# A change to a kernel

A Trainium2 kernel in raw Bass. Each change is traced through the code before it is run; then its result is given, and at the end why.

## The inputs

From the reference program:

~~~python
kernel_name = 'mk_adj_resnorm_d1_adj_r2_04494c'
_drawn_inputs = setup_inputs
def setup_inputs(seed: int=0):
    np.random.seed(seed)
    _w = jnp.asarray
    def _rec_inputs():
        import jax
        import jax.numpy as jnp
        _gk = jax.random.key(seed)
        x = -0.001003 + 1 * jax.random.normal(jax.random.fold_in(_gk, 1), (4096, 128), jnp.float32)
        _a = jax.random.bernoulli(jax.random.fold_in(_gk, 2), 0.00390625, (4096, 4096))
        adj = _a.astype(jnp.int32)
        return (x, adj)
    x, adj = _rec_inputs()
    def _L0_gnn_setup():
        import jax, jax.numpy as jnp
        import numpy as np
        IN_FEATURES = 128
        OUT_FEATURES = 128
        N_HEADS = 4
        N_HIDDEN = OUT_FEATURES // N_HEADS
        N_NODES = 3072
        SLOPE = 0.01
        MASK_VAL = -9000000000000000.0
        key = jax.random.key(seed)
        k1, k2, k3, k4 = jax.random.split(key, 4)
        h = jax.random.normal(k1, (N_NODES, IN_FEATURES), dtype=jnp.float32)
        adj_mat = jax.random.randint(k2, (N_NODES, N_NODES), 0, 2, dtype=jnp.int32)
        W = jax.random.normal(k3, (IN_FEATURES, N_HIDDEN * N_HEADS), dtype=jnp.float32) * (1.414 * np.sqrt(2.0 / (IN_FEATURES + N_HIDDEN * N_HEADS)))
        a = jax.random.normal(k4, (N_HEADS, 2 * N_HIDDEN, 1), dtype=jnp.float32) * (1.414 * np.sqrt(2.0 / (2 * N_HIDDEN + 1)))
        return {'h': h, 'adj_mat': adj_mat, 'W': W, 'a': a}
    _L0_gnn_all = _L0_gnn_setup()
    _L0_gnn_in = {k: v for k, v in _L0_gnn_all.items() if k in ('W', 'a')}
    del _L0_gnn_all
    return {'x': x, 'adj': adj, 'L0_gnn_W': _L0_gnn_in['W'], 'L0_gnn_a': _L0_gnn_in['a']}
def setup_inputs(seed=0):
    import zlib
    import numpy as np
    out = dict(_drawn_inputs(seed))
    spreads = {}
    factors = {}
    for name, (base, spread) in spreads.items():
        noise = np.random.default_rng([zlib.crc32(name.encode()), seed]).standard_normal(out[name].shape)
        drawn = base * np.exp(spread * noise) if base else spread * noise
        out[name] = jnp.asarray(drawn.astype(out[name].dtype))
    for name, factor in factors.items():
        out[name] = (out[name] * factor).astype(out[name].dtype)
    return out
~~~

## The kernel

This version passes the check below.

~~~python
import concourse.bass as bass
from concourse import mybir
from contextlib import ExitStack
def graph_attention_residual_norm(
    nc: bass.Bass,
    x: bass.AP,
    adj: bass.AP,
    W: bass.AP,
    a: bass.AP,
    score_rows: bass.AP,
    out: bass.AP,
):
    fp32 = mybir.dt.float32
    bf16 = mybir.dt.bfloat16
    fp8 = mybir.dt.float8e4
    i32 = mybir.dt.int32
    u32 = mybir.dt.uint32
    u8 = mybir.dt.uint8
    ALU = mybir.AluOpType
    ACT = mybir.ActivationFunctionType
    AX = mybir.AxisListType
    N, F = x.shape
    H = a.shape[0]
    D = F // H
    K = D + 1
    PARTS = 3
    KP = PARTS * K
    P = 128
    R = 2
    B = N // (P * R)
    T = B * R
    GT = 4
    GB = GT // R
    G = T // GT
    CH = 1024
    NCH = N // CH
    NT = CH // P
    HB = B // 2
    HALF = N // 2
    STEPS = 2 * NT
    GROUPS = H * G
    ALLG = NCH * GROUPS
    ACC = 6
    PER = 2
    BANK = 512
    NB_ACC = NT // PER
    READS = NB_ACC // 2
    DVE_TILES = (1, 1, 1, 1, 0)
    BY_MATMUL = (0, 0, 1)
    ACT_STORES = tuple(range(0, STEPS, 2))
    CONVERT_FROM, CONVERT_SPAN = 0, GROUPS - 6
    TURN_LAG = 0
    CONVERT_FROM_0, CONVERT_SPAN_0 = 10, GROUPS - 11
    DVE_STORE_LAG, ACT_STORE_LAG = 4, 6
    JOIN_AT = 2
    FINISH_AT = (4, 6)
    X_AT = 10
    SROW_AFTER = 6
    FIRST_CONVERT = (0, 0, 1, 1, 2, 2, 3, 3)
    FIRST_TURN = (0, 0, 1, 1, 2, 2, 3, 3)
    FIRST_STORE = (2, 2, 3, 3, 4, 4, 5, 5)
    SPLIT_AT = (None, 1, 4, 7)
    SPLIT_DVE_LAG, SPLIT_ACT_LAGS = 2, (5, 7, 8)
    BIG = float(2 ** 60)
    TINY = float(2.0 ** -100)
    EPS = 1e-5
    CSLOTS, ISLOTS, JSLOTS = 4, 3, 3
    EDGE, I_SHIFT = -0.125, 5
    XSUMS = N // BANK
    HALF_STEPS = NT
    PROJ_CONVERT = {2: 1, 8: 2, 13: 3}
    PROJ_TURN = {4: 0, 9: 1, 14: 2}
    PROJ_STORE = {7: 0, 12: 1}
    EARLY = HALF_STEPS
    convert_at, turn_at, store_at = {}, {}, {}
    for k in range(EARLY, STEPS):
        i = k - EARLY
        convert_at.setdefault(FIRST_CONVERT[i], []).append(k)
        turn_at.setdefault(FIRST_TURN[i], []).append(k)
        store_at.setdefault(FIRST_STORE[i], []).append(k)
    for k in range(STEPS, NCH * STEPS):
        c, i = k // STEPS, k % STEPS
        start, span = (CONVERT_FROM_0, CONVERT_SPAN_0) if c == 1 else (CONVERT_FROM, CONVERT_SPAN)
        at = (c - 1) * GROUPS + start + i * span // (STEPS - 1)
        convert_at.setdefault(at, []).append(k)
        turn_at.setdefault(at + TURN_LAG, []).append(k)
        needed = c * GROUPS + (0 if i < HALF_STEPS else G // 2)
        by = (at + ACT_STORE_LAG, needed + 1) if i in ACT_STORES else (at + DVE_STORE_LAG, needed - 1)
        store_at.setdefault(min(by), []).append(k)
    def dve_tiles(g):
        return DVE_TILES[g % len(DVE_TILES)]
    def j_by_matmul(g):
        return bool(BY_MATMUL[g % len(BY_MATMUL)])
    def act_stores(k):
        return k < STEPS or k % STEPS in ACT_STORES
    def stores_before(k, by_act):
        return sum(act_stores(i) == by_act for i in range(k))
    act_before = [0]
    dve_before = [0]
    j_groups = [g for g in range(ALLG) if not j_by_matmul(g)]
    j_before = [0]
    for g in range(ALLG):
        act_before.append(act_before[-1] + GT - dve_tiles(g))
        dve_before.append(dve_before[-1] + dve_tiles(g))
        j_before.append(j_before[-1] + (not j_by_matmul(g)))
    def bank_of(s, j):
        return ((s % H) * NB_ACC + j) % ACC
    def reads_before(s, j):
        had = [(s0, j0) for s0 in range(s) for j0 in range(NB_ACC) if bank_of(s0, j0) == bank_of(s, j)]
        return had[-1][0] * READS + had[-1][1] // 2 + 1 if had else None
    ctx = ExitStack()
    with ctx:
        def sb(name, shape, dt):
            return ctx.enter_context(nc.sbuf_tensor(name, shape, dt))
        def pb(name, shape, dt):
            return ctx.enter_context(nc.psum_tensor(name, shape, dt))
        def sem(name):
            return ctx.enter_context(nc.semaphore(name))
        adj_rows = sb("adj_rows", [P, 2, HALF], i32)
        edge_rows = sb("edge_rows", [P, 2, HALF], fp8)
        edges = sb("edges", [P, 2, G, GB * CH * R], u8)
        above = sb("above", [P, CSLOTS, GB * CH * R], u8)
        ij = sb("ij", [P, ISLOTS + JSLOTS, GB * CH * R], u8)
        imat, jmat = ij[:, 0:ISLOTS, :], ij[:, ISLOTS:, :]
        weights = sb("weights", [P, T + 1, H, 2 * KP], bf16)
        srow = sb("srow", [P, 2, CH], fp32)
        heads = sb("heads", [P, NT, H, K], fp32)
        joined = sb("joined", [P, NT, 2, K], fp32)
        y = sb("y", [P, NT, F], fp32)
        rden = sb("rden", [P, NT, H], fp32)
        stats = sb("stats", [P, NT, 6], fp32)
        moments = sb("moments", [P, NT, 2], fp32)
        rstd = sb("rstd", [P, NT], fp32)
        power = sb("power", [P, NT], fp32)
        ident = sb("ident", [P, P], fp32)
        ident16 = sb("ident16", [P, P], bf16)
        ones = sb("ones", [P, P], bf16)
        onesf = sb("onesf", [H, P], fp32)
        wraw = sb("wraw", [P, F], fp32)
        avec = sb("avec", [P, H, 2, D], fp32)
        wprod = sb("wprod", [P, H, 2, D], fp32)
        wa = sb("wa", [P, 2, H], fp32)
        wx = sb("wx", [P, H * K + H], fp32)
        xsum = sb("xsum", [P, XSUMS], fp32)
        t = sb("t", [P, T, H], fp32)
        tneg = sb("tneg", [P, T, H], fp32)
        tbig = sb("tbig", [P, T, H], fp32)
        eA = sb("eA", [P, T, H], fp32)
        eB = sb("eB", [P, T, H], fp32)
        ab = sb("ab", [P, T, H, 2], fp32)
        tmax = sb("tmax", [P, H], fp32)
        tcol = sb("tcol", [H, 1], fp32)
        tdiag = sb("tdiag", [H, H], fp32)
        tall = sb("tall", [P, H], fp32)
        meanw = sb("meanw", [P, H, K], fp32)
        split = sb("split", [P, T * K], fp32)
        s_all = sb("s_all", [P, H, T], fp32)
        s_turned = sb("s_turned", [H * T, P], fp32)
        early = edges[:, 1, :, :].rearrange("p g c -> p (g c)").bitcast(fp32)
        WIDE = H * K + H
        features = early[:, 0:T * WIDE].rearrange("p (t c) -> p t c", t=T)
        h1 = features[:, :, 0:H * K].rearrange("p t (h k) -> p t h k", h=H)
        unsplit = [early[:, T * WIDE + i * T * K:T * WIDE + (i + 1) * T * K] for i in range(3)] + [split[:, :]]
        xq = above[:, :, :].rearrange("p s c -> p (s c)").bitcast(fp32)[:, 0:T * F].rearrange(
            "p (b r f) -> p b r f", b=B, r=R)
        xT = ij[:, :, :].rearrange("p s c -> p (s c)").bitcast(fp32)[:, 0:T * F]
        def split_a(h):
            return unsplit[h % 2].rearrange("p (t k) -> p t k", k=K)
        def split_b(h):
            return unsplit[2 + h % 2].rearrange("p (t k) -> p t k", k=K)
        def part_of(h, side, part):
            return weights[:, 0:T, h, side * KP + part * K:side * KP + (part + 1) * K]
        acc_all = pb("acc_all", [P, ACC, PER, BANK // PER], fp32)
        acc = acc_all[:, :, :, 0:2 * KP]
        tr = [pb(f"tr{i}", [P, 2 * BANK], bf16) for i in range(2)]
        def columns(i, j):
            first = (i // R) * CH * R + i % R
            if j is None:
                return slice(first, first + CH * R - R + 1, R)
            return slice(first + j * P * R, first + (j + 1) * P * R - R + 1, R)
        def start_bank(u):
            return acc_all[:, u % ACC, :, :].rearrange("p j c -> p (j c)")
        U_XT = 0
        U_PROJ = U_XT + N // BANK
        U_S = U_PROJ + T // 2
        U_MEAN = U_S + 1
        U_TMAX = U_MEAN + 1
        U_TALL = U_TMAX + 1
        U_ALL = U_TALL + 1
        VECTOR_READS = tuple(range(U_PROJ + 1, U_S, 2)) + (U_MEAN, U_TMAX, U_TALL)
        x_in = [sem(f"x_in{i}") for i in range(2)]
        w_in, a_in, y_in = sem("w_in"), sem("a_in"), sem("y_in")
        adj_in = [sem(f"adj_in{i}") for i in range(2)]
        srow_in = [sem(f"srow_in{i}") for i in range(2)]
        s_out, y_out = sem("s_out"), sem("y_out")
        ident_ready, consts_ready = sem("ident_ready"), sem("consts_ready")
        pool_chain = sem("pool_chain")
        dve_chain = sem("dve_chain")
        wx_ready = sem("wx_ready")
        start_filled = sem("start_filled")
        start_read_act = sem("start_read_act")
        start_read_dve = sem("start_read_dve")
        s_ready = sem("s_ready")
        tmax_ready, tdiag_ready = sem("tmax_ready"), sem("tdiag_ready")
        t_ready = sem("t_ready")
        exp_in, exp_done = sem("exp_in"), sem("exp_done")
        a_residual1, a_residual2 = sem("a_residual1"), sem("a_residual2")
        b_product = sem("b_product")
        b_residual1, b_residual2 = sem("b_residual1"), sem("b_residual2")
        b_high = sem("b_high")
        a_middle, b_middle = sem("a_middle"), sem("b_middle")
        a_split, b_split = sem("a_split"), sem("b_split")
        mean_split = sem("mean_split")
        rows_converted = sem("rows_converted")
        words_turned = sem("words_turned")
        stored_act, stored_dve = sem("stored_act"), sem("stored_dve")
        act_above, dve_above = sem("act_above"), sem("dve_above")
        i_ready, j_ready = sem("i_ready"), sem("j_ready")
        group_summed = sem("group_summed")
        sums_read = sem("sums_read")
        rden_ready, added = sem("rden_ready"), sem("added")
        moments_ready, rstd_ready, y_normed = sem("moments_ready"), sem("rstd_ready"), sem("y_normed")
        def store_place(k):
            c, n, half = k // STEPS, k % NT, k // NT % 2
            blocks = edges[:, c % 2, :, :].rearrange("p g (b x) -> p (g b) x", b=GB)
            return blocks[:, half * HB:(half + 1) * HB, n * P * R:(n + 1) * P * R]
        def start_was_read(eng, u):
            by_dve = sum(v <= u for v in VECTOR_READS)
            if u in VECTOR_READS:
                eng.wait_ge(start_read_dve, by_dve)
            else:
                eng.wait_ge(start_read_act, u + 1 - by_dve)
        def heads_are_split(eng):
            eng.wait_ge(exp_in, 2)
            eng.wait_ge(a_split, H)
            eng.wait_ge(b_split, H)
        def was_stored(eng, k):
            eng.wait_ge(stored_act if act_stores(k) else stored_dve, stores_before(k + 1, act_stores(k)))
        block = ctx.enter_context(nc.Block())
        x_tiles = x.rearrange("(b q r) f -> q b (r f)", q=P, r=R)
        x_rows = x.rearrange("(c b q r) f -> c q b r f", c=NCH, q=P, r=R)
        out_rows = out.rearrange("(c b q r) f -> c q b r f", c=NCH, q=P, r=R)
        y_rows = y[:, :, :].rearrange("p (b r) f -> p b r f", r=R)
        adj_tiles = adj.rearrange("(b q r) m -> b r q m", q=P, r=R)
        @block.sync
        def _(sp):
            for i in range(2):
                sp.dma_start(xq[:, i * HB:(i + 1) * HB, :, :].rearrange("p b r f -> p b (r f)"),
                             x_tiles[:, i * HB:(i + 1) * HB, :]).then_inc(x_in[i], 16)
            sp.dma_start(wraw[:, :], W).then_inc(w_in, 16)
            sp.dma_start(avec[:, :, :, :].rearrange("p h k d -> p (h k d)"),
                         a.rearrange("h e o -> (h e o)").partition_broadcast(P)).then_inc(a_in, 16)
            def load_adj(k):
                if k >= 2:
                    sp.wait_ge(rows_converted, k - 1)
                n, half = k // STEPS * NT + k % NT, k // NT % 2
                sp.dma_start(adj_rows[:, k % 2, :],
                             adj_tiles[n // R, n % R, :, half * HALF:(half + 1) * HALF]).then_inc(adj_in[k % 2], 16)
            def load_srow(s):
                c, h = s // H, s % H
                if s >= 2:
                    sp.wait_ge(act_above, act_before[(s - 1) * G])
                    sp.wait_ge(dve_above, dve_before[(s - 1) * G])
                sp.dma_start(srow[:, s % 2, :],
                             score_rows[h, c * CH:(c + 1) * CH].partition_broadcast(P)).then_inc(srow_in[s % 2], 16)
            for k in range(SROW_AFTER):
                load_adj(k)
            sp.wait_ge(s_out, 16)
            load_srow(0)
            load_srow(1)
            for k in range(SROW_AFTER, EARLY + 2):
                load_adj(k)
            sp.dma_start(y_rows, x_rows[0]).then_inc(y_in, 16)
            for g in range(ALLG):
                c, gc, s = g // GROUPS, g % GROUPS, g // G
                if g % G == 0 and s >= 1 and s + 1 < NCH * H:
                    load_srow(s + 1)
                for k in convert_at.get(g, ()):
                    if k + 2 < NCH * STEPS:
                        load_adj(k + 2)
                if gc == X_AT and c:
                    sp.wait_ge(y_normed, c)
                    sp.dma_start(out_rows[c - 1], y_rows).then_inc(y_out, 16)
                    sp.wait_ge(y_out, 16 * c)
                    sp.dma_start(y_rows, x_rows[c]).then_inc(y_in, 16)
            sp.wait_ge(y_normed, NCH)
            sp.dma_start(out_rows[NCH - 1], y_rows).then_inc(y_out, 16)
            sp.wait_ge(y_out, 16 * NCH)
        @block.gpsimd
        def _(pool):
            made = [0]
            def link(ins):
                made[0] += 1
                ins.then_inc(pool_chain, 1)
                pool.wait_ge(pool_chain, made[0])
            link(pool.memset(ident[:, :], 0.0))
            pool.affine_select(out=ident[:, :], in_=ident[:, :], compare_op=ALU.not_equal, fill=1.0,
                               base=0, pattern=[[-1, P]], channel_multiplier=1).then_inc(ident_ready, 1)
            pool.wait_ge(ident_ready, 1)
            link(pool.tensor_copy(ident16[:, :], ident[:, :]))
            link(pool.memset(ones[:, :], 1.0))
            link(pool.memset(power[:, :], -0.5))
            link(pool.memset(meanw[:, :, :], 0.0))
            pool.memset(onesf[:, :], 1.0).then_inc(consts_ready, 1)
            pool.wait_ge(exp_done, 2)
            link(pool.tensor_scalar(eB[:, :, :], eB[:, :, :], -1.0, 0.0, ALU.mult, ALU.add))
            for h in range(H):
                if h >= 2:
                    pool.wait_ge(b_split, h - 1)
                pool.tensor_tensor(split_b(h), h1[:, :, h, :],
                                   eB[:, :, h:h + 1].broadcast_to([P, T, K]), ALU.mult).then_inc(b_product, 1)
                for part in range(2):
                    pool.wait_ge((b_high, b_middle)[part], h + 1)
                    pool.tensor_tensor(split_b(h), split_b(h), part_of(h, 1, part),
                                       ALU.subtract).then_inc((b_residual1, b_residual2)[part], 1)
            for c in range(NCH):
                pool.wait_ge(moments_ready, c + 1)
                link(pool.tensor_scalar(rstd[:, :], moments[:, :, 1], 1.0, EPS, ALU.mult, ALU.add))
                pool.tensor_tensor(rstd[:, :], rstd[:, :], power[:, :], ALU.pow).then_inc(rstd_ready, 1)
        @block.scalar
        def _(act):
            def store_edges(k):
                act.wait_ge(words_turned, k + 1)
                c = k // STEPS
                if c == 1:
                    heads_are_split(act)
                if c >= 2:
                    act.wait_ge(group_summed, (c - 1) * GROUPS)
                act.copy(store_place(k).bitcast(fp32), tr[k % 2][:, :].bitcast(fp32).rearrange("p (b n) -> p b n", b=HB)
                         ).then_inc(stored_act, 1)
            for k in range(N // BANK):
                act.wait_ge(start_filled, U_XT + k + 1)
                nc.scalar.activation(xT[:, k * BANK:(k + 1) * BANK], start_bank(U_XT + k), ACT.Identity,
                                     accum_out=xsum[:, k:k + 1]).then_inc(start_read_act, 1)
            for p in range(T // 2):
                if p % 2 == 0:
                    act.wait_ge(start_filled, U_PROJ + p + 1)
                    act.copy(features[:, 2 * p:2 * p + 2, :].rearrange("p t c -> p (t c)"),
                             start_bank(U_PROJ + p)[:, 0:2 * WIDE]).then_inc(start_read_act, 1)
                if p in PROJ_STORE:
                    store_edges(PROJ_STORE[p])
            act.wait_ge(start_filled, U_S + 1)
            act.copy(s_turned[:, :], start_bank(U_S)[:, 0:P]).then_inc(start_read_act, 1)
            start_was_read(act, U_S)
            act.dma_start(score_rows.rearrange("h (t q) -> (h t) q", q=P), s_turned[:, :]).then_inc(s_out, 16)
            for k in range(len(PROJ_STORE), 4):
                store_edges(k)
            act.wait_ge(exp_in, 1)
            nc.scalar.activation(eA[:, :, :], eA[:, :, :], ACT.Exp).then_inc(exp_done, 1)
            nc.scalar.activation(eB[:, :, :], eB[:, :, :], ACT.Exp, scale=0.01).then_inc(exp_done, 1)
            act.wait_ge(exp_in, 2)
            nc.scalar.activation(ab[:, :, :, :], ab[:, :, :, :], ACT.Exp).then_inc(exp_done, 1)
            def split_head(h, part):
                act.wait_ge((b_product, b_residual1, b_residual2)[part], h + 1)
                act.copy(part_of(h, 1, part), split_b(h)).then_inc((b_high, b_middle, b_split)[part], 1)
                if part < PARTS - 1:
                    act.wait_ge((a_residual1, a_residual2)[part], h + 1)
                    act.copy(part_of(h, 0, part + 1), split_a(h)).then_inc((a_middle, a_split)[part], 1)
            store_edges(4)
            split_head(0, 0)
            store_edges(5)
            split_head(0, 1)
            store_edges(6)
            split_head(0, 2)
            store_edges(7)
            act.wait_ge(t_ready, 1)
            for g in range(ALLG):
                c, gc, h, b, s = g // GROUPS, g % GROUPS, g // G % H, g % G, g // G
                if b == 0:
                    act.wait_ge(srow_in[s % 2], 16 * (s // 2 + 1))
                if g >= CSLOTS:
                    act.wait_ge(i_ready, g - CSLOTS + 1)
                for i in range(GT - dve_tiles(g)):
                    nc.scalar.activation(above[:, g % CSLOTS, columns(i, None)], srow[:, s % 2, :], ACT.Sigmoid,
                                         bias=tbig[:, b * GT + i, h:h + 1], scale=BIG).then_inc(act_above, 1)
                for k in store_at.get(g, ()):
                    if act_stores(k):
                        store_edges(k)
                for hs in range(1, H):
                    for part in range(PARTS):
                        if g == SPLIT_AT[hs] + SPLIT_ACT_LAGS[part]:
                            split_head(hs, part)
        @block.vector
        def _(dve):
            made = [0]
            def link(ins):
                made[0] += 1
                ins.then_inc(dve_chain, 1)
                dve.wait_ge(dve_chain, made[0])
            def convert(k):
                dve.wait_ge(adj_in[k % 2], 16 * (k // 2 + 1))
                if k >= 2:
                    dve.wait_ge(words_turned, k - 1)
                nc.vector.tensor_scalar(edge_rows[:, k % 2, :], adj_rows[:, k % 2, :], 0.0, EDGE,
                                        ALU.is_gt, ALU.mult, saturate=False).then_inc(rows_converted, 1)
            def store_edges(k):
                dve.wait_ge(words_turned, k + 1)
                c = k // STEPS
                if c == 1:
                    heads_are_split(dve)
                if c >= 2:
                    dve.wait_ge(group_summed, (c - 1) * GROUPS)
                nc.vector.tensor_copy(store_place(k).bitcast(u32), tr[k % 2][:, :].bitcast(u32).rearrange("p (b n) -> p b n", b=HB)
                                      ).then_inc(stored_dve, 1)
            dve.wait_ge(w_in, 16)
            dve.wait_ge(a_in, 16)
            w3 = wraw[:, :].rearrange("p (h d) -> p h d", h=H)
            link(nc.vector.tensor_tensor(wprod[:, :, :, :], w3.unsqueeze(2).broadcast_to([P, H, 2, D]),
                                         avec[:, :, :, :], ALU.mult))
            link(nc.vector.tensor_reduce(wa[:, :, :].rearrange("p k h -> p h k"), wprod[:, :, :, :], AX.X, ALU.add))
            by_head = wx[:, 0:H * K].rearrange("p (h k) -> p h k", h=H)
            nc.vector.tensor_copy(by_head[:, :, 0:D], w3)
            nc.vector.tensor_copy(by_head[:, :, D], wa[:, 1, :])
            nc.vector.tensor_copy(wx[:, H * K:], wa[:, 0, :]).then_inc(wx_ready, 1)
            convert(0)
            for p in range(T // 2):
                if p % 2:
                    dve.wait_ge(start_filled, U_PROJ + p + 1)
                    nc.vector.tensor_copy(features[:, 2 * p:2 * p + 2, :].rearrange("p t c -> p (t c)"),
                                          start_bank(U_PROJ + p)[:, 0:2 * WIDE]).then_inc(start_read_dve, 1)
                if p in PROJ_CONVERT:
                    convert(PROJ_CONVERT[p])
            start_was_read(dve, U_S - 1)
            start_was_read(dve, U_S - 2)
            nc.vector.tensor_copy(s_all[:, :, :].rearrange("p h t -> p t h"),
                                  features[:, :, H * K:]).then_inc(s_ready, 1)
            link(nc.vector.tensor_copy(t[:, :, :], h1[:, :, :, D]))
            nc.vector.tensor_reduce(tmax[:, :], t[:, :, :].rearrange("p t h -> p h t"), AX.X,
                                    ALU.max).then_inc(tmax_ready, 1)
            nc.vector.memset(h1[:, :, :, D], 1.0)
            dve.wait_ge(consts_ready, 1)
            dve.wait_ge(start_filled, U_MEAN + 1)
            link(nc.vector.tensor_scalar(meanw[0:XSUMS, :, :].rearrange("p h k -> p (h k)"),
                                         start_bank(U_MEAN)[0:XSUMS, 0:H * K], TINY, None,
                                         ALU.mult))
            link(nc.vector.memset(meanw[0:XSUMS, :, D], TINY * (N // XSUMS)))
            dve.wait_ge(start_filled, U_TMAX + 1)
            link(nc.vector.tensor_reduce(tcol[:, :], start_bank(U_TMAX)[0:H, 0:P], AX.X, ALU.max))
            nc.vector.tensor_scalar(tdiag[:, :], ident[0:H, 0:H], tcol[:, :], None,
                                    ALU.mult).then_inc(tdiag_ready, 1)
            dve.sem_inc(start_read_dve, 2)
            nc.vector.tensor_scalar(tneg[:, :, :], t[:, :, :], -1.0, None, ALU.mult)
            nc.vector.tensor_scalar(tbig[:, :, :], t[:, :, :], BIG, None, ALU.mult).then_inc(t_ready, 1)
            both = weights[:, T, :, :].rearrange("p h (z c k) -> p h z c k", z=2, k=K)
            for part in range(PARTS):
                link(nc.vector.tensor_copy(both[:, :, :, part, :], meanw[:, :, :].unsqueeze(2).broadcast_to([P, H, 2, K])))
                if part < PARTS - 1:
                    link(nc.vector.tensor_tensor(meanw[:, :, :], meanw[:, :, :], both[:, :, 0, part, :], ALU.subtract))
            nc.vector.sem_inc(mean_split, 1)
            dve.wait_ge(start_filled, U_TALL + 1)
            nc.vector.tensor_copy(tall[:, :], start_bank(U_TALL)[:, 0:H]).then_inc(start_read_dve, 1)
            dve.wait_ge(start_read_dve, len(VECTOR_READS))
            for to in (eA, eB):
                last = nc.vector.tensor_tensor(to[:, :, :], t[:, :, :],
                                               tall[:, :].unsqueeze(1).broadcast_to([P, T, H]), ALU.subtract)
            last.then_inc(exp_in, 1)
            dve.wait_ge(start_filled, U_S + 1)
            s_th = s_all[:, :, :].rearrange("p h t -> p t h")
            link(nc.vector.tensor_tensor(s_th, s_th, tall[:, :].unsqueeze(1).broadcast_to([P, T, H]),
                                         ALU.add))
            nc.vector.tensor_scalar(ab[:, :, :, 0], s_th, 0.99, 0.0, ALU.mult, ALU.min)
            nc.vector.tensor_scalar(ab[:, :, :, 1], s_th, -0.99, 0.0, ALU.mult,
                                    ALU.min).then_inc(exp_in, 1)
            def compare(g):
                h, b, s = g // G % H, g % G, g // G
                n = dve_tiles(g)
                if n and b < 2:
                    dve.wait_ge(srow_in[s % 2], 16 * (s // 2 + 1))
                if n and g >= CSLOTS:
                    dve.wait_ge(i_ready, g - CSLOTS + 1)
                for i in range(GT - n, GT):
                    nc.vector.tensor_scalar(above[:, g % CSLOTS, columns(i, None)], srow[:, s % 2, :],
                                            tneg[:, b * GT + i, h:h + 1], None, ALU.is_ge).then_inc(dve_above, 1)
            def split_head(h, part):
                if part == 0:
                    if h >= 2:
                        dve.wait_ge(a_split, h - 1)
                    link(nc.vector.tensor_tensor(split_a(h), h1[:, :, h, :],
                                                 eA[:, :, h:h + 1].broadcast_to([P, T, K]), ALU.mult))
                    link(nc.vector.tensor_copy(part_of(h, 0, 0), split_a(h)))
                else:
                    dve.wait_ge(a_middle, h + 1)
                nc.vector.tensor_tensor(split_a(h), split_a(h), part_of(h, 0, part),
                                        ALU.subtract).then_inc((a_residual1, a_residual2)[part], 1)
            convert(4)
            dve.wait_ge(exp_done, 1)
            split_head(0, 0)
            convert(5)
            split_head(0, 1)
            convert(6)
            convert(7)
            def make_i(g):
                c, b = g // GROUPS, g % G
                dve.wait_ge(act_above, act_before[g + 1])
                dve.wait_ge(dve_above, dve_before[g + 1])
                if g % GROUPS in (0, G // 2):
                    steps = STEPS * c + (HALF_STEPS if g % GROUPS == 0 else STEPS)
                    dve.wait_ge(stored_act, stores_before(steps, True))
                    if stores_before(steps, False):
                        dve.wait_ge(stored_dve, stores_before(steps, False))
                if g == 0:
                    dve.wait_ge(start_filled, U_ALL)
                if g >= ISLOTS:
                    dve.wait_ge(group_summed, g - ISLOTS + 1)
                nc.vector.scalar_tensor_tensor(imat[:, g % ISLOTS, :].bitcast(u32),
                                               above[:, g % CSLOTS, :].bitcast(u32), I_SHIFT,
                                               edges[:, c % 2, b, :].bitcast(u32), ALU.logical_shift_left,
                                               ALU.bitwise_and).then_inc(i_ready, 1)
            def make_j(g):
                c, b = g // GROUPS, g % G
                n = j_before[g]
                dve.wait_ge(i_ready, g + 1)
                if n >= JSLOTS:
                    dve.wait_ge(group_summed, j_groups[n - JSLOTS] + 1)
                nc.vector.tensor_tensor(jmat[:, n % JSLOTS, :].bitcast(u32), imat[:, g % ISLOTS, :].bitcast(u32),
                                        edges[:, c % 2, b, :].bitcast(u32), ALU.bitwise_xor).then_inc(j_ready, 1)
            def join(s):
                c, h = s // H, s % H
                dve.wait_ge(group_summed, (s + 1) * G)
                for i in range(READS):
                    first = bank_of(s, 2 * i)
                    view = acc[:, first:first + 2, :, :].rearrange("p b j (z c k) -> p (b j) z k c", z=2, k=K)
                    nc.vector.tensor_reduce(joined[:, i * NT // READS:(i + 1) * NT // READS, :, :], view, AX.X,
                                            ALU.add).then_inc(sums_read, 1)
                dve.wait_ge(sums_read, (s + 1) * READS)
                if s == 0:
                    dve.wait_ge(exp_done, 3)
                rows = ab[:, c * NT:(c + 1) * NT, h, :]
                link(nc.vector.tensor_tensor(joined[:, :, :, :], joined[:, :, :, :],
                                             rows.unsqueeze(3).broadcast_to([P, NT, 2, K]), ALU.mult))
                link(nc.vector.tensor_tensor(heads[:, :, h, :], joined[:, :, 0, :], joined[:, :, 1, :], ALU.add))
            def finish(c, part):
                if part == 0:
                    link(nc.vector.reciprocal(rden[:, :, :], heads[:, :, :, D]))
                    link(nc.vector.tensor_tensor(heads[:, :, :, 0:D], heads[:, :, :, 0:D],
                                                 rden[:, :, :].unsqueeze(3).broadcast_to([P, NT, H, D]), ALU.mult))
                    dve.wait_ge(y_in, 16 * (c + 1))
                    y4 = y[:, :, :].rearrange("p j (h d) -> p j h d", h=H)
                    link(nc.vector.tensor_tensor(y4, y4, heads[:, :, :, 0:D], ALU.add))
                    for j in range(NT):
                        last = nc.vector.bn_stats(stats[:, j, :], y[:, j, :])
                    link(last)
                    for j in range(NT):
                        last = nc.vector.bn_aggr(moments[:, j, :], stats[:, j, :])
                    last.then_inc(moments_ready, 1)
                else:
                    dve.wait_ge(rstd_ready, c + 1)
                    for j in range(NT):
                        last = nc.vector.tensor_scalar(y[:, j, :], y[:, j, :], moments[:, j, 0:1], rstd[:, j:j + 1],
                                                       ALU.subtract, ALU.mult)
                    last.then_inc(y_normed, 1)
            compare(0)
            for g in range(ALLG):
                c, gc, b, s = g // GROUPS, g % GROUPS, g % G, g // G
                if g + 1 < ALLG:
                    compare(g + 1)
                make_i(g)
                for k in store_at.get(g, ()):
                    if not act_stores(k):
                        store_edges(k)
                for k in convert_at.get(g, ()):
                    convert(k)
                for hs in range(1, H):
                    for part in range(PARTS - 1):
                        if g == SPLIT_AT[hs] + part * SPLIT_DVE_LAG:
                            split_head(hs, part)
                if b == JOIN_AT and s:
                    join(s - 1)
                if not j_by_matmul(g):
                    make_j(g)
                if c and gc in FINISH_AT:
                    finish(c - 1, FINISH_AT.index(gc))
            join(NCH * H - 1)
            finish(NCH - 1, 0)
            finish(NCH - 1, 1)
        @block.tensor
        def _(pe):
            def turn_words(k):
                pe.wait_ge(rows_converted, k + 1)
                if k >= 2:
                    was_stored(pe, k - 2)
                for b in range(HB):
                    last = nc.tensor.transpose(tr[k % 2][:, b * P:(b + 1) * P],
                                               edge_rows[:, k % 2, b * P * R:(b + 1) * P * R].bitcast(bf16),
                                               ident16[:, :])
                last.then_inc(words_turned, 1)
            def free_bank(u):
                if u >= ACC:
                    start_was_read(pe, u - ACC)
                return start_bank(u)
            pe.wait_ge(ident_ready, 1)
            for k in range(N // BANK):
                pe.wait_ge(x_in[2 * k // (N // BANK)], 16)
                to = free_bank(U_XT + k)
                for i in range(GT):
                    last = nc.tensor.transpose(to[:, i * P:(i + 1) * P], xq[:, k * GB + i // R, i % R, :], ident[:, :])
                last.then_inc(start_filled, 1)
            pe.wait_ge(wx_ready, 1)
            pe.wait_ge(consts_ready, 1)
            for p in range(T // 2):
                if p in PROJ_TURN:
                    turn_words(PROJ_TURN[p])
                to = free_bank(U_PROJ + p)
                start_was_read(pe, U_XT + p // 2)
                for z in range(2):
                    k = 2 * p + z
                    last = nc.tensor.matmul(to[:, z * WIDE:(z + 1) * WIDE], xT[:, k * P:(k + 1) * P], wx[:, :],
                                            start=True, stop=True)
                last.then_inc(start_filled, 1)
            to = free_bank(U_S)
            pe.wait_ge(s_ready, 1)
            nc.tensor.transpose(to[:, 0:P], s_all[:, :, :].rearrange("p h t -> p (h t)"),
                                ident[:, :]).then_inc(start_filled, 1)
            nc.tensor.matmul(free_bank(U_MEAN)[0:XSUMS, 0:H * K], xsum[:, :],
                             wx[:, 0:H * K], start=True, stop=True).then_inc(start_filled, 1)
            to = free_bank(U_TMAX)
            pe.wait_ge(tmax_ready, 1)
            nc.tensor.transpose(to[0:H, 0:P], tmax[:, :], ident[:, :]).then_inc(start_filled, 1)
            to = free_bank(U_TALL)
            pe.wait_ge(tdiag_ready, 1)
            nc.tensor.matmul(to[:, 0:H], onesf[:, :], tdiag[:, :], start=True, stop=True).then_inc(start_filled, 1)
            for k in range(len(PROJ_TURN), EARLY):
                turn_words(k)
            for u in range(U_ALL - ACC, U_ALL):
                start_was_read(pe, u)
            for g in range(ALLG):
                c, gc, h, b, s = g // GROUPS, g % GROUPS, g // G % H, g % G, g // G
                for k in turn_at.get(g, ()):
                    turn_words(k)
                if b == 0 and c == 0:
                    if h == 0:
                        pe.wait_ge(mean_split, 1)
                    pe.wait_ge(a_split, h + 1)
                    pe.wait_ge(b_split, h + 1)
                pe.wait_ge(i_ready, g + 1)
                if not j_by_matmul(g):
                    pe.wait_ge(j_ready, j_before[g + 1])
                for j in range(NT):
                    bank = bank_of(s, j // PER)
                    if b == 0 and j % PER == 0:
                        had = reads_before(s, j // PER)
                        if had:
                            pe.wait_ge(sums_read, had)
                        nc.tensor.matmul(acc[:, bank, :, :], ones[:, :],
                                         weights[:, T, h, :].unsqueeze(1).broadcast_to([P, PER, 2 * KP]),
                                         start=True, stop=False, skip_group_check=True)
                    to = acc[:, bank, j % PER, :]
                    for i in range(GT):
                        k = b * GT + i
                        cols = columns(i, j)
                        i_m = imat[:, g % ISLOTS, cols].bitcast(fp8)
                        if j_by_matmul(g):
                            nc.tensor.matmul(to, i_m, weights[:, k, h, :], start=False, stop=False,
                                             skip_group_check=True)
                            j_m = edges[:, c % 2, b, cols].bitcast(fp8)
                        else:
                            nc.tensor.matmul(to[:, 0:KP], i_m, weights[:, k, h, 0:KP], start=False, stop=False,
                                             skip_group_check=True)
                            j_m = jmat[:, j_before[g] % JSLOTS, cols].bitcast(fp8)
                        last = nc.tensor.matmul(to[:, KP:2 * KP], j_m, weights[:, k, h, KP:2 * KP], start=False,
                                                stop=(b == G - 1 and i == GT - 1), skip_group_check=True)
                last.then_inc(group_summed, 1)
def kernel(x, adj, L0_gnn_W, L0_gnn_a):
    import numpy as np
    import concourse.bacc as bacc
    from concourse.bass_utils import run_bass_kernel_spmd
    nc = bacc.Bacc("TRN2", target_bir_lowering=False, num_devices=1)
    arrays = {"x": x, "adj": adj, "W": L0_gnn_W, "a": L0_gnn_a}
    arrays = {name: np.ascontiguousarray(value) for name, value in arrays.items()}
    args = [nc.dram_tensor(name, v.shape, mybir.dt.from_np(v.dtype), kind="ExternalInput").ap()
            for name, v in arrays.items()]
    heads = arrays["a"].shape[0]
    rows, features = arrays["x"].shape
    score_rows = nc.dram_tensor("score_rows", (heads, rows), mybir.dt.float32, kind="Internal").ap()
    out = nc.dram_tensor("out", (rows, features), mybir.dt.float32, kind="ExternalOutput").ap()
    graph_attention_residual_norm(nc, *args, score_rows, out)
    r = run_bass_kernel_spmd(nc, [arrays], core_ids=[0])
    return r.results[0]["out"]
~~~

## The check

Each version is built for the chip and then run in the instruction-level simulator with its race detector on. The run must end, and the outputs must be finite and agree with the reference within bounds. A version can fail by a data race, a semaphore race, a deadlock, NaN or inf, wrong values, a read of memory that it has not written, or a refusal by the build. The simulator fills memory that was never written with NaN and refuses most reads of bytes that still belong to an earlier tile.

## Change 1, to the kernel above

~~~diff
--- before.py
+++ after.py
@@ -56,11 +56,12 @@
     FINISH_AT = (4, 6)
     X_AT = 10
     SROW_AFTER = 6
-    FIRST_CONVERT = (0, 0, 1, 1, 2, 2, 3, 3)
+    FIRST_CONVERT = (-1, 0, 1, 1, 2, 2, 3, 3)
     FIRST_TURN = (0, 0, 1, 1, 2, 2, 3, 3)
-    FIRST_STORE = (2, 2, 3, 3, 4, 4, 5, 5)
+    FIRST_STORE = (0, 1, 2, 2, 3, 3, 4, 4)
+    FIRST_BY_ACT = 4
     SPLIT_AT = (None, 1, 4, 7)
-    SPLIT_DVE_LAG, SPLIT_ACT_LAGS = 2, (5, 7, 8)
+    SPLIT_DVE_LAG, SPLIT_ACT_LAGS = 2, (3, 5, 6)
     BIG = float(2 ** 60)
     TINY = float(2.0 ** -100)
     EPS = 1e-5
@@ -92,7 +93,7 @@
     def j_by_matmul(g):
         return bool(BY_MATMUL[g % len(BY_MATMUL)])
     def act_stores(k):
-        return k < STEPS or k % STEPS in ACT_STORES
+        return k < FIRST_BY_ACT or k >= STEPS and k % STEPS in ACT_STORES
     def stores_before(k, by_act):
         return sum(act_stores(i) == by_act for i in range(k))
     act_before = [0]
@@ -183,11 +184,11 @@
         U_XT = 0
         U_PROJ = U_XT + N // BANK
         U_S = U_PROJ + T // 2
-        U_MEAN = U_S + 1
-        U_TMAX = U_MEAN + 1
+        U_TMAX = U_S + 1
         U_TALL = U_TMAX + 1
-        U_ALL = U_TALL + 1
-        VECTOR_READS = tuple(range(U_PROJ + 1, U_S, 2)) + (U_MEAN, U_TMAX, U_TALL)
+        U_MEAN = U_TALL + 1
+        U_ALL = U_MEAN + 1
+        VECTOR_READS = tuple(range(U_PROJ + 1, U_S, 2)) + (U_TMAX, U_TALL, U_MEAN)
         x_in = [sem(f"x_in{i}") for i in range(2)]
         w_in, a_in, y_in = sem("w_in"), sem("a_in"), sem("y_in")
         adj_in = [sem(f"adj_in{i}") for i in range(2)]
@@ -268,7 +269,7 @@
             sp.wait_ge(s_out, 16)
             load_srow(0)
             load_srow(1)
-            for k in range(SROW_AFTER, EARLY + 2):
+            for k in range(SROW_AFTER, EARLY + len(convert_at[-1]) + 2):
                 load_adj(k)
             sp.dma_start(y_rows, x_rows[0]).then_inc(y_in, 16)
             for g in range(ALLG):
@@ -350,36 +351,42 @@
             nc.scalar.activation(eB[:, :, :], eB[:, :, :], ACT.Exp, scale=0.01).then_inc(exp_done, 1)
             act.wait_ge(exp_in, 2)
             nc.scalar.activation(ab[:, :, :, :], ab[:, :, :, :], ACT.Exp).then_inc(exp_done, 1)
-            def split_head(h, part):
+            def round_a(h, part):
+                act.wait_ge((a_residual1, a_residual2)[part - 1], h + 1)
+                act.copy(part_of(h, 0, part), split_a(h)).then_inc((a_middle, a_split)[part - 1], 1)
+            def round_b(h, part):
                 act.wait_ge((b_product, b_residual1, b_residual2)[part], h + 1)
                 act.copy(part_of(h, 1, part), split_b(h)).then_inc((b_high, b_middle, b_split)[part], 1)
-                if part < PARTS - 1:
-                    act.wait_ge((a_residual1, a_residual2)[part], h + 1)
-                    act.copy(part_of(h, 0, part + 1), split_a(h)).then_inc((a_middle, a_split)[part], 1)
-            store_edges(4)
-            split_head(0, 0)
-            store_edges(5)
-            split_head(0, 1)
-            store_edges(6)
-            split_head(0, 2)
-            store_edges(7)
-            act.wait_ge(t_ready, 1)
-            for g in range(ALLG):
-                c, gc, h, b, s = g // GROUPS, g % GROUPS, g // G % H, g % G, g // G
-                if b == 0:
-                    act.wait_ge(srow_in[s % 2], 16 * (s // 2 + 1))
-                if g >= CSLOTS:
-                    act.wait_ge(i_ready, g - CSLOTS + 1)
-                for i in range(GT - dve_tiles(g)):
+            def compare(g, tiles):
+                h, b, s = g // G % H, g % G, g // G
+                for i in tiles:
                     nc.scalar.activation(above[:, g % CSLOTS, columns(i, None)], srow[:, s % 2, :], ACT.Sigmoid,
                                          bias=tbig[:, b * GT + i, h:h + 1], scale=BIG).then_inc(act_above, 1)
+            act.wait_ge(t_ready, 1)
+            act.wait_ge(srow_in[0], 16)
+            mine = [(g, i) for g in range(2) for i in range(GT - dve_tiles(g))]
+            rounds = [(round_b, 0), (round_a, 1), (round_b, 1), (round_a, 2), (round_b, 2)]
+            for at, (g, i) in enumerate(mine):
+                compare(g, (i,))
+                if at < len(rounds):
+                    rounds[at][0](0, rounds[at][1])
+            for g in range(ALLG):
+                s = g // G
+                if g >= 2:
+                    if g % G == 0:
+                        act.wait_ge(srow_in[s % 2], 16 * (s // 2 + 1))
+                    if g >= CSLOTS:
+                        act.wait_ge(i_ready, g - CSLOTS + 1)
+                    compare(g, range(GT - dve_tiles(g)))
                 for k in store_at.get(g, ()):
                     if act_stores(k):
                         store_edges(k)
                 for hs in range(1, H):
                     for part in range(PARTS):
                         if g == SPLIT_AT[hs] + SPLIT_ACT_LAGS[part]:
-                            split_head(hs, part)
+                            round_b(hs, part)
+                            if part < PARTS - 1:
+                                round_a(hs, part + 1)
         @block.vector
         def _(dve):
             made = [0]
@@ -420,40 +427,28 @@
                                           start_bank(U_PROJ + p)[:, 0:2 * WIDE]).then_inc(start_read_dve, 1)
                 if p in PROJ_CONVERT:
                     convert(PROJ_CONVERT[p])
+            start_was_read(dve, U_S - 2)
             start_was_read(dve, U_S - 1)
-            start_was_read(dve, U_S - 2)
             nc.vector.tensor_copy(s_all[:, :, :].rearrange("p h t -> p t h"),
                                   features[:, :, H * K:]).then_inc(s_ready, 1)
             link(nc.vector.tensor_copy(t[:, :, :], h1[:, :, :, D]))
             nc.vector.tensor_reduce(tmax[:, :], t[:, :, :].rearrange("p t h -> p h t"), AX.X,
                                     ALU.max).then_inc(tmax_ready, 1)
             nc.vector.memset(h1[:, :, :, D], 1.0)
-            dve.wait_ge(consts_ready, 1)
-            dve.wait_ge(start_filled, U_MEAN + 1)
-            link(nc.vector.tensor_scalar(meanw[0:XSUMS, :, :].rearrange("p h k -> p (h k)"),
-                                         start_bank(U_MEAN)[0:XSUMS, 0:H * K], TINY, None,
-                                         ALU.mult))
-            link(nc.vector.memset(meanw[0:XSUMS, :, D], TINY * (N // XSUMS)))
             dve.wait_ge(start_filled, U_TMAX + 1)
             link(nc.vector.tensor_reduce(tcol[:, :], start_bank(U_TMAX)[0:H, 0:P], AX.X, ALU.max))
             nc.vector.tensor_scalar(tdiag[:, :], ident[0:H, 0:H], tcol[:, :], None,
                                     ALU.mult).then_inc(tdiag_ready, 1)
-            dve.sem_inc(start_read_dve, 2)
-            nc.vector.tensor_scalar(tneg[:, :, :], t[:, :, :], -1.0, None, ALU.mult)
-            nc.vector.tensor_scalar(tbig[:, :, :], t[:, :, :], BIG, None, ALU.mult).then_inc(t_ready, 1)
-            both = weights[:, T, :, :].rearrange("p h (z c k) -> p h z c k", z=2, k=K)
-            for part in range(PARTS):
-                link(nc.vector.tensor_copy(both[:, :, :, part, :], meanw[:, :, :].unsqueeze(2).broadcast_to([P, H, 2, K])))
-                if part < PARTS - 1:
-                    link(nc.vector.tensor_tensor(meanw[:, :, :], meanw[:, :, :], both[:, :, 0, part, :], ALU.subtract))
-            nc.vector.sem_inc(mean_split, 1)
+            dve.sem_inc(start_read_dve, 1)
             dve.wait_ge(start_filled, U_TALL + 1)
             nc.vector.tensor_copy(tall[:, :], start_bank(U_TALL)[:, 0:H]).then_inc(start_read_dve, 1)
-            dve.wait_ge(start_read_dve, len(VECTOR_READS))
+            start_was_read(dve, U_TALL)
             for to in (eA, eB):
                 last = nc.vector.tensor_tensor(to[:, :, :], t[:, :, :],
                                                tall[:, :].unsqueeze(1).broadcast_to([P, T, H]), ALU.subtract)
             last.then_inc(exp_in, 1)
+            nc.vector.tensor_scalar(tneg[:, :, :], t[:, :, :], -1.0, None, ALU.mult)
+            nc.vector.tensor_scalar(tbig[:, :, :], t[:, :, :], BIG, None, ALU.mult).then_inc(t_ready, 1)
             dve.wait_ge(start_filled, U_S + 1)
             s_th = s_all[:, :, :].rearrange("p h t -> p t h")
             link(nc.vector.tensor_tensor(s_th, s_th, tall[:, :].unsqueeze(1).broadcast_to([P, T, H]),
@@ -486,9 +481,29 @@
             dve.wait_ge(exp_done, 1)
             split_head(0, 0)
             convert(5)
+            store_edges(4)
             split_head(0, 1)
+            dve.wait_ge(consts_ready, 1)
+            dve.wait_ge(start_filled, U_MEAN + 1)
+            link(nc.vector.tensor_scalar(meanw[0:XSUMS, :, :].rearrange("p h k -> p (h k)"),
+                                         start_bank(U_MEAN)[0:XSUMS, 0:H * K], TINY, None,
+                                         ALU.mult))
+            dve.sem_inc(start_read_dve, 1)
+            link(nc.vector.memset(meanw[0:XSUMS, :, D], TINY * (N // XSUMS)))
+            both = weights[:, T, :, :].rearrange("p h (z c k) -> p h z c k", z=2, k=K)
+            for part in range(PARTS):
+                link(nc.vector.tensor_copy(both[:, :, :, part, :], meanw[:, :, :].unsqueeze(2).broadcast_to([P, H, 2, K])))
+                if part < PARTS - 1:
+                    link(nc.vector.tensor_tensor(meanw[:, :, :], meanw[:, :, :], both[:, :, 0, part, :], ALU.subtract))
+            nc.vector.sem_inc(mean_split, 1)
             convert(6)
+            store_edges(5)
+            compare(0)
             convert(7)
+            store_edges(6)
+            for k in convert_at[-1]:
+                convert(k)
+            store_edges(7)
             def make_i(g):
                 c, b = g // GROUPS, g % G
                 dve.wait_ge(act_above, act_before[g + 1])
@@ -549,15 +564,14 @@
                         last = nc.vector.tensor_scalar(y[:, j, :], y[:, j, :], moments[:, j, 0:1], rstd[:, j:j + 1],
                                                        ALU.subtract, ALU.mult)
                     last.then_inc(y_normed, 1)
-            compare(0)
             for g in range(ALLG):
                 c, gc, b, s = g // GROUPS, g % GROUPS, g % G, g // G
                 if g + 1 < ALLG:
                     compare(g + 1)
-                make_i(g)
                 for k in store_at.get(g, ()):
                     if not act_stores(k):
                         store_edges(k)
+                make_i(g)
                 for k in convert_at.get(g, ()):
                     convert(k)
                 for hs in range(1, H):
@@ -611,14 +625,14 @@
             pe.wait_ge(s_ready, 1)
             nc.tensor.transpose(to[:, 0:P], s_all[:, :, :].rearrange("p h t -> p (h t)"),
                                 ident[:, :]).then_inc(start_filled, 1)
-            nc.tensor.matmul(free_bank(U_MEAN)[0:XSUMS, 0:H * K], xsum[:, :],
-                             wx[:, 0:H * K], start=True, stop=True).then_inc(start_filled, 1)
             to = free_bank(U_TMAX)
             pe.wait_ge(tmax_ready, 1)
             nc.tensor.transpose(to[0:H, 0:P], tmax[:, :], ident[:, :]).then_inc(start_filled, 1)
             to = free_bank(U_TALL)
             pe.wait_ge(tdiag_ready, 1)
             nc.tensor.matmul(to[:, 0:H], onesf[:, :], tdiag[:, :], start=True, stop=True).then_inc(start_filled, 1)
+            nc.tensor.matmul(free_bank(U_MEAN)[0:XSUMS, 0:H * K], xsum[:, :],
+                             wx[:, 0:H * K], start=True, stop=True).then_inc(start_filled, 1)
             for k in range(len(PROJ_TURN), EARLY):
                 turn_words(k)
             for u in range(U_ALL - ACC, U_ALL):
~~~

### Trace

1. Hunks in order.
- Constants: `FIRST_CONVERT` starts at -1, `FIRST_STORE` is earlier, `FIRST_BY_ACT = 4` is new, and the ACT split lags become (3,5,6).
- `act_stores`: steps 4 to 15 move to DVE (tr PSUM reads, edges slot 0 writes, `stored_act`/`stored_dve`).
- Start banks: U_S=24, U_TMAX=25, U_TALL=26, U_MEAN=27 (banks 0, 1, 2, 3), U_ALL=28.
- SP: the early loads run over k=6..10.
- ACT: `split_head` splits into `round_a`/`round_b`, interleaved with the compares of groups 0 and 1.
- DVE start: the mean block moves later, `sem_inc` becomes 1+1, and tneg/tbig move after eA/eB.
- DVE prelude: stores 4..7, `compare(0)` and convert(8) are added.
- DVE loop: stores come before `make_i`.
- PE: the mean matmul comes after U_TALL.

2. Tables. convert_at = {-1:[8], 0:[9], 1:[10,11], 2:[12,13], 3:[14,15]}. turn_at = {0:[8,9], 1:[10,11], 2:[12,13], 3:[14,15]}. store_at = {0:[8], 1:[9], 2:[10,11], 3:[12,13], 4:[14,15]}. Does SP load every step once? It loads 0..5, then `range(6, 8+1+2)` = 6..10. At g=0, k=9 loads 11; g=1 loads 12 and 13; g=3 loads 16 and 17. There is no gap and no repeat. load_adj(10) waits for `rows_converted` 9, which is convert(8) in the DVE prelude; of the loads, convert(8) itself needs none past load 8.

3. Start-bank semaphores. VECTOR_READS = 9,11,..,23 (eight), then 25, 26, 27. DVE waits for 8 through `start_was_read(dve, U_S - 1)`; swapping the two waits changes nothing. The tcol reduce is linked, so it has completed before `dve.sem_inc(start_read_dve, 1)` gives 9. The tall copy gives 10, and `start_was_read(dve, U_TALL)` asks for 8+2=10, which orders tall before eA. Later the linked mean read is followed by a `sem_inc` to 11. PE asks for 9, 10 and 11 for u=25, 26, 27. Each `sem_inc` starts from a settled count, so no increment can stand in for another.

4. PE banks. `free_bank(25)` needs u=19 read, 26 needs u=20 and 27 needs u=21, all projection reads that do not depend on later work. Could acc reuse bank 3 before the mean is read? `for u in range(U_ALL - ACC, U_ALL)` covers u=27 and needs count 11. Closed.

5. The removed wait. `dve.wait_ge(consts_ready, 1)` used to precede the tdiag read of ident, which Pool writes. The remaining wait before tdiag is `start_filled >= U_TMAX+1`, and PE increments that only after its own `ident_ready` and `consts_ready` waits. Order is therefore transitive. meanw, memset by Pool, still has `consts_ready` directly before its first DVE write.

6. tneg has no increment of its own. The Trainium skill warns that consecutive DVE operations do not make a read-after-write safe. Between tneg and `compare(0)` stand tbig, the linked s_all addition, split_head(0,0) and the linked mean operations, so the chain wait covers it. tbig reaches ACT through `t_ready`. The h1 memset to 1.0 precedes the linked tcol, and it reaches Pool through exp_in and exp_done.

7. Is there a cycle in the prelude? ACT stores 2 and 3 (turn 3's own waits are for converts 0..3 and store 1), then exponentiates, then waits for `t_ready` and `srow_in[0]`. SP needs convert(3) for load 5, then s_out; both are earlier. DVE does convert(4), split_head(0,0), convert(5), then store 4, which needs turn 4: convert(4) and ACT store 2. split_head(0,1) waits for a_middle 1. ACT reaches it after compare(0,0), round_b(0,0), compare(0,1): Pool gives b_product after exp_done 2, and a_residual1 is already issued. The mean block needs start_filled 28, which PE gives before turn 3.

8. The rest of the prelude: convert(6); store 5 needs turn 5 (convert 5, store 3); `compare(0)` waits for srow; convert(7) needs load 7, itself waiting for convert 5; store 6 needs turn 6 (convert 6, store 4); convert(8) needs words_turned 7; store 7 needs turn 7 (convert 7, store 5). Every item is earlier. The other ACT rounds alternate with Pool in the order b_high, b_residual1, b_middle, b_residual2, and round_a(0,2) needs split_head(0,1).

9. Main loop, first groups. g=0: DVE store 8 needs turn 8, i.e. convert 8 and store 6, both in the prelude. `make_i(0)` needs stored_act 4 and stored_dve 4 (steps 4..7). convert(9) then releases turn 9. g=1: store 9 needs turn 9. g=2: store 10 needs turn 10, behind PE group 0, whose i, j, mean and split inputs come from earlier work. g=3: store 12 needs turn 12 behind group 1. g=4: stores 14 and 15 need turns after group 2, and converts 14 and 15 ran at g=3. `make_i(4)` then wants stored_dve 12, exactly steps 4..15, now issued in front of it. With the old order of store and make_i this would have hung; the moved block closes it.

10. Can DVE stores during g=0..4 overwrite bytes being read? Half 1 goes to blocks 8..15, groups 4..7 of slot 0, while make_i(0..3) reads groups 0..3. tr has two tiles, and each turn waits through `was_stored(pe, k - 2)`, which uses the same `act_stores`.

11. Splits. DVE split_head(1,1) at g=3 needs a_middle 2 from ACT at g=4; ACT compare(4) needs i_ready 1 only. Head 2: DVE g=6 needs ACT g=7, which needs i_ready 4, i.e. make_i(3). Head 3: DVE g=9 needs ACT g=10 (i_ready 7). DVE reuse at h=3, g=7 needs a_split 2 from ACT g=6. Pool's h=2 and h=3 wait for b_split 1 and 2, from the prelude and ACT g=7. At ACT g=7 and g=10 the loop emits the older head first. All heads finish by ACT g=13; the first chunk-1 store is DVE g=15, and ACT compare(13) needs only i_ready 10.

12. Later chunks. With stores ahead of make_i, k=31 at g=35 needs turn 31 at PE g=31, which needs store 29 at DVE g=32, which needs turn 29 at PE g=28. PE g=32 turn 32 needs ACT store 30 at g=35, which needs i_ready 32, make_i(31). No loop forms. For k=33 at g=37, group_summed 32 and turn 33 follow join(3) at g=34.

13. Aliases. `compare(0)` and ACT's early compares write above over xq, but both follow start_filled counts beyond the x transposes. ij over xT is still guarded by `start_filled, U_ALL`. The new DVE copies use the u32 form and operand memories already used for later steps.

14. No fault found. The riskiest new access is DVE's own storing of steps 4..15, met by `dve.wait_ge(stored_dve, stores_before(steps, False))` and `was_stored`; both counts agree. The forecast is a clean run, with a missed wait cycle as the remaining doubt.

Verdict before the run: it passes the check (chance of passing: 90 in 100).

### Result

The version passed the check.

## Why change 1 passed

A near version deadlocked:

~~~text
DeadlockException: Deadlock detected!
simulate(): machine quiescent with 29 timeline(s) still parked — deadlock:
  core 0 I-1162: parked on SemWait { wait: SyncWait { sync_type: semaphore, id: 105, ant_name: Some("adj_in0"), wait_mode: sem_ge_imm, wait_value: Some(96), wait_reg: None }, receive_overhead_ns: 11 }
  core 0 I-270: parked on SemWait { wait: SyncWait { sync_type: semaphore, id: 132, ant_name: Some("b_middle"), wait_mode: sem_ge_imm, wait_value: Some(2), wait_reg: None }, receive_overhead_ns: 35 }
[cut]
~~~

From that version to this one:

~~~diff
--- before.py
+++ after.py
@@ -270,5 +270,5 @@
             load_srow(0)
             load_srow(1)
-            for k in range(SROW_AFTER, EARLY + 2):
+            for k in range(SROW_AFTER, EARLY + len(convert_at[-1]) + 2):
                 load_adj(k)
             sp.dma_start(y_rows, x_rows[0]).then_inc(y_in, 16)
~~~

The easiest place to break is the hand-over of adjacency loads from SP's early loop to its main loop. The main loop loads `k + 2` for each k in `convert_at.get(g, ())`, starting at g=0. Moving step 8 to key -1 takes it out of that loop, so its pair, load 10, must come from the early loop. `range(SROW_AFTER, EARLY + len(convert_at[-1]) + 2)` runs 6..10; g=0 then loads 11 and g=1 loads 12 and 13.

The near version's `EARLY + 2` stops at 9, and nobody loads step 10. Loads 0, 2, 4, 6 and 8 bring `adj_in0` to 80. `convert(10)` waits for 16 * (10 // 2 + 1) = 96, the value in the message. Load 12 cannot supply it, because it waits for `rows_converted` 11, which needs that convert.

The `b_middle` 2 wait follows from this: ACT gives it at g=6, but is held at g=4, where `round_a(1, 1)` waits for `a_residual1` 2. DVE gives that in `split_head(1, 0)` at g=1, which stands behind the stuck `convert(10)`.

The old bound stood in the passing kernel, protected by `FIRST_CONVERT` starting at 0: g=0 held steps 8 and 9 and loaded 10 and 11. The rule, one load per convert, comes from the code.

The trace in hindsight. The forecast was right. Step 2 decided it: it counted the loads as 6..10, then 11, 12 and 13, with no gap, which is what the near version lacks. Step 12 is false in part: "group_summed 32 and turn 33 follow join(3)". `join(3)` itself waits for `group_summed` 32, so that count comes first; turn 33 does follow it, since PE's group 32 reuses the banks join(3) reads. No loop forms either way. Step 14 named the DVE stores as the riskiest access and passed over the load range. The clean run settles its doubt about a missed wait cycle in the simulator; the chip is not run.

To carry over. When a step moves out of a loop that also triggers a later load, list every load index across the prelude and the main loop and check that each convert has exactly one.
